# A change to a kernel

A Trainium2 kernel in raw Bass. Each change is traced through the code before it is run; then its result is given, and at the end why.

## The inputs

From the reference program:

~~~python
kernel_name = 'mk_audio_tower_d1_tok_audfeat512_r4_4b8731'
~~~

The reference program's inputs, by name, type and shape:

~~~text
x: float32 [32, 375, 128]
L0_tok_W: float32 [128, 128]
L0_tok_b: float32 [128]
L0_attn_Wu: float32 [384, 128]
L0_attn_bu: float32 [384]
L0_attn_Wv: float32 [384, 128]
L0_attn_bv: float32 [384]
L0_attn_Wo: float32 [128, 384]
L0_attn_bo: float32 [128]
L0_attn_Wp: float32 [128, 1]
L0_attn_bp: float32 [128]
L0_attn_Wl: float32 [3, 128, 128]
L0_attn_bl: float32 [3, 128]
L0_attn_Wr: float32 [384, 128]
L0_attn_br: float32 [384]
L0_ffn_Wg: float32 [128, 8]
L0_ffn_bg: float32 [8]
L0_ffn_W1: float32 [8, 128, 512]
L0_ffn_b1: float32 [8, 512]
L0_ffn_W2: float32 [8, 512, 128]
L0_ffn_b2: float32 [8, 128]
~~~

## The kernel

This version passes the check below. Parts that the changes do not touch are left out, as marked.

~~~python
from contextlib import ExitStack
import concourse.bass as bass
from concourse import mybir
F32 = mybir.dt.float32
F32R = mybir.dt.float32r
I32 = mybir.dt.int32
U32 = mybir.dt.uint32
ALU = mybir.AluOpType
ACT = mybir.ActivationFunctionType
P = 128
B, L, D = 32, 375, 128
K = 128
LO = L - K + 1
HALF = LO // 2
NB = 2
TOK = NB * LO
T = B // NB
PAIRS = T // 2
CH = 384
MC = CH // P
NE, FF = 8, 512
FC = FF // P
GROUPS = TOK // HALF
LN_EPS = 1e-5
SKEW = LO + HALF
LAGS = 512
Q = 64
QG = 4
GR = CH // QG
IT, GI = NE, GR // NE
M_TOK, M_L0, M_R, M_UVG, M_END = 0, 128, 512, 896, 1672
UVG = 2 * CH + NE
C_TOKB, C_WP, C_BP, C_BL, C_BR, C_BO, C_B2, C_END = 0, 1, 2, 3, 6, 9, 10, 18
def build(nc, x, feat, mats, wo, cols, rows, b1, w1, w2, out):
    h_dram = nc.dram_tensor("h_dram", [T, P, TOK], F32).ap()
    u_dram = nc.dram_tensor("u_dram", [T, P, MC, TOK], F32).ap()
    lag_dram = nc.dram_tensor("lag_dram", [CH, LAGS], F32).ap()
    o_dram = nc.dram_tensor("o_dram", [CH, B, LO], F32).ap()
    comb_dram = nc.dram_tensor("comb_dram", [2, NE * GROUPS, HALF], F32).ap()
    with ExitStack() as ctx:
        def sem(name):
            return ctx.enter_context(nc.semaphore(name))
        def in_sbuf(stack):
            return lambda name, shape, dt=F32: stack.enter_context(nc.sbuf_tensor(name, shape, dt))
        bank = [ctx.enter_context(nc.psum_tensor(f"bank{i}", [P, 512], F32)) for i in range(8)]
        sb = in_sbuf(ctx)
        wo_sb = sb("wo_sb", [P, MC, P])
        col_sb = sb("col_sb", [P, C_END])
        row_sb = sb("row_sb", [1, UVG])
# ... lines 50 to 63 left out
        r_ms = lb("r_ms", [P, LAGS])
        r_rms = lb("r_rms", [P, LAGS])
        w_layer = lb("w_layer", [P, P])
        b_layer = lb("b_layer", [P, 1])
        r_inv = lb("r_inv", [P, LAGS])
        r_g = lb("r_g", [P, LAGS])
        lag_sb = lb("lag_sb", [P, MC, LAGS])
        featT = lb("featT", [P, B])
        coef = lb("coef", [P, 3, B])
        pw = lb("pw", [P, 8, B])
        den = lb("den", [P, 7, B])
        tok_bias = lb("tok_bias", [P, 1])
        ee = [lb(f"ee{s}", [P, NB, LO - 1]) for s in range(2)]
        lag_stack.close()
        w1_hi = sb("w1_hi", [P, NE, FF], F32R)
        w1_lo = sb("w1_lo", [P, NE, FF], F32R)
        early = ExitStack()
        eb = in_sbuf(early)
        V = eb("V", [HALF, CH, 2, B])
        first = ExitStack()
        fb = in_sbuf(first)
        iota_i = fb("iota_i", [P, GROUPS, NE], I32)
        xt = [fb(f"xt{s}", [P, NB, L]) for s in range(2)]
        tn = [fb(f"tn{s}", [P, 3, NB]) for s in range(2)]
        sc = [fb(f"sc{s}", [P, NB, L]) for s in range(2)]
        ht = [fb(f"ht{s}", [P, TOK]) for s in range(2)]
        sq1 = [fb(f"sq1{s}", [P, TOK]) for s in range(2)]
        xc1 = [fb(f"xc1{s}", [P, TOK]) for s in range(2)]
        spread = [fb(f"spread{s}", [HALF, GROUPS, HALF]) for s in range(2)]
        rs_v, rs_y, rs_t = (fb(n, [HALF, 2 * GROUPS]) for n in ("rs_v", "rs_y", "rs_t"))
        rs_half = fb("rs_half", [HALF, 2 * GROUPS], I32)
        xn1 = [fb(f"xn1{s}", [P, TOK]) for s in range(2)]
        hl1 = [[fb(f"hl1{par}{s}", [P, 2, TOK], F32R) for s in range(2)] for par in range(2)]
        ut = [fb(f"ut{s}", [P, MC, TOK]) for s in range(2)]
        uvg_hi = fb("uvg_hi", [P, UVG], F32R)
        uvg_lo = fb("uvg_lo", [P, UVG], F32R)
        mat_sb = fb("mat_sb", [P, M_END])
        first.close()
        third = ExitStack()
        hb = in_sbuf(third)
        TR = 6
        skew = [hb(f"skew{r}", [P, QG, Q + Q + SKEW]) for r in range(TR)]
        ot = [hb(f"ot{q}", [P, 4, LO]) for q in range(3)]
        vst = [hb(f"vst{q}", [HALF, 16, 2, B]) for q in range(3)]
        w1_raw = hb("w1_raw", [P, FF])
        b1_raw = row_sb[:, 0:FF]
        third.close()
        early.close()
        w2_hi = sb("w2_hi", [P, NE, FF], F32R)
        w2_lo = sb("w2_lo", [P, NE, FF], F32R)
        w2_raw = [sb(f"w2_raw{k}", [P, FF]) for k in range(2)]
        uu0, hh0 = sb("uu0", [P, MC, TOK]), sb("hh0", [P, TOK])
        uu = [uu0, sb("uu1", [P, MC, TOK])]
        oo = [sb(f"oo{s}", [P, MC, TOK]) for s in range(2)]
        hh = [hh0, sb("hh1", [P, TOK])]
        h2 = [sb(f"h2{s}", [P, TOK]) for s in range(2)]
        centre_r = sb("centre_r", [P, P], F32R)
        mean_r = sb("mean_r", [P, P], F32R)
        h2_hi = sb("h2_hi", [P, TOK], F32R)
        h2_lo = sb("h2_lo", [P, TOK], F32R)
        sq2 = sb("sq2", [P, TOK])
        sq2_hi = sb("sq2_hi", [P, TOK], F32R)
        sq2_lo = sb("sq2_lo", [P, TOK], F32R)
        lnv2 = sb("lnv2", [P, TOK])
        y02 = sb("y02", [P, TOK])
        ys2 = sb("ys2", [P, TOK])
        nt2 = sb("nt2", [P, TOK])
        xn2 = sb("xn2", [P, TOK])
        hl3 = [sb(f"hl3{s}", [P, 2, TOK], F32R) for s in range(2)]
        lg = sb("lg", [HALF, GROUPS, NE])
        top = sb("top", [HALF, GROUPS, 8])
        topi = sb("topi", [HALF, GROUPS, 8], U32)
        topf = sb("topf", [HALF, GROUPS, 8])
        turn = sb("turn", [P, 1])
        gap = sb("gap", [HALF, GROUPS])
        ed = sb("ed", [HALF, GROUPS])
        es = sb("es", [HALF, GROUPS])
        pr = sb("pr", [HALF, 2, GROUPS])
        oh = sb("oh", [HALF, 2, GROUPS, NE])
        comb = sb("comb", [HALF, NE, GROUPS])
        cT = sb("cT", [NE * GROUPS, HALF])
        cb = [sb(f"cb{s}", [P, NE, TOK]) for s in range(2)]
        NR = 4
        hid_hi = [sb(f"hid_hi{r}", [P, TOK], F32R) for r in range(NR)]
        hid_lo = [sb(f"hid_lo{r}", [P, TOK], F32R) for r in range(NR)]
        scaled = [sb(f"scaled{r}", [P, TOK]) for r in range(2)]
        acc = [sb(f"acc{s}", [P, TOK]) for s in range(2)]
        wo_in = sem("wo_in")
# ... lines 152 to 158 left out
        lag_add, lag_inv, lag_g, lag_mm = sem("lag_add"), sem("lag_inv"), sem("lag_g"), sem("lag_mm")
        lag_out, lag_stored = sem("lag_out"), sem("lag_stored")
        x_in = [sem(f"x_in{s}") for s in range(2)]
        conv_steps, conv_done = sem("conv_steps"), sem("conv_done")
# ... lines 163 to 165 left out
        hi_done, lo_done = sem("hi_done"), sem("lo_done")
        stored1 = [sem(f"stored1{s}") for s in range(2)]
        uv_mm, uv_act = sem("uv_mm"), sem("uv_act")
        u_stored = [sem(f"u_stored{s}") for s in range(2)]
        skew_in = [sem(f"skew_in{r}") for r in range(TR)]
        v_staged = sem("v_staged")
# ... lines 172 to 190 left out
        H_CR, XN_CR, XC_CR, UV_CR, UM_CR, EV_CR, W_CR, DMA_CR = 4, 2, 2, 4, 14, 4, 1, 16
        RS = 12
        def m(a, n):
            return mat_sb[:, a:a + n]
        def col(c):
            return col_sb[:, c:c + 1]
        block = ctx.enter_context(nc.Block())
        @block.sync
        def _(sp):
            for s in range(2):
                sp.sem_inc(stored1[s], DMA_CR)
                sp.sem_inc(u_stored[s], DMA_CR)
            for q in range(3):
                sp.sem_inc(o_stored[q], DMA_CR)
            sp.dma_start(mat_sb[:], mats).then_inc(mats_in, 16)
            sp.dma_start(wo_sb[:], wo).then_inc(wo_in, 16)
# ... lines 207 to 211 left out
            def store_h(g):
                for s in range(2):
                    t = 2 * g + s
                    sp.wait_ge(h_done, H_CR + 2 * t + 2)
                    sp.dma_start(h_dram[bass.ds(t, 1)].rearrange("a p n -> (a p) n"), ht[s][:]).then_inc(stored1[s], 16)
            with sp.Fori(0, PAIRS - 1) as g:
                for s in range(2):
                    t = 2 * g + s
                    sp.wait_ge(conv_done, 2 * t + 2)
                    sp.dma_start(xt[s][:], x[:, bass.ds(NB * (t + 2), NB), :]).then_inc(x_in[s], 16)
                store_h(g)
            store_h(PAIRS - 1)
            sp.wait_ge(lag_out, MC)
            sp.dma_start(lag_dram.rearrange("(m p) n -> p m n", p=P), lag_sb[:]).then_inc(lag_stored, 16)
            sp.wait_ge(lag_stored, 16)
            def load_skew(g, r):
                if r % 4 == 0:
                    n, width, dst = Q, SKEW + Q, skew[r % TR][0:Q, :, Q:Q + SKEW + Q]
                else:
                    n, width = Q // 2, SKEW + Q + Q // 2
                    dst = skew[r % TR][Q:Q + n, :, 0:width]
                src = bass.AP(lag_dram.tensor, lag_dram.offset + QG * g * LAGS, [[1, n], [LAGS, QG], [1, width]])
                sp.dma_start(dst, src).then_inc(skew_in[r % TR], 16)
            def load_w1(e):
                sp.dma_start(w1_raw[:], w1[:, bass.ds(e, 1)].rearrange("p a n -> p (a n)")).then_inc(w1_in, 16)
                sp.dma_start(b1_raw, b1[bass.ds(e, 1), :]).then_inc(w1_in, 16)
            def load_w2(i):
                for k in range(2):
                    sp.dma_start(w2_raw[k][:], w2[:, bass.ds(2 * i - NE + k, 1)].rearrange("p a n -> p (a n)")
                                 ).then_inc(w2_in[k], 16)
            o_groups = o_dram.rearrange("(n q c) b l -> n (c b) q l", q=4, c=QG)
            sp.wait_ge(lo_done, T)
            for s in range(2):
                sp.wait_ge(stored1[s], DMA_CR + 16 * PAIRS)
            for r in range(TR):
                if r == 4:
                    for s in range(2):
                        sp.wait_ge(u_stored[s], DMA_CR + 16 * PAIRS)
                    sp.wait_ge(uv_mm, UM_CR + 7 * T)
                load_skew(r, r)
            load_w1(0)
            def toeplitz(i, more, second=False):
                for q in range(3):
                    if second and q == 1:
                        sp.wait_ge(v_staged, 12)
                        if not isinstance(i, int):
                            sp.wait_ge(w2_lo_done, 2 * i - NE + W_CR)
                        load_w2(i)
                    for r in range(4 * q, 4 * q + 4):
                        if more or r < GI - TR:
                            g = GI * i + r
                            sp.wait_ge(toep_mm, g + 1)
                            load_skew(g + TR, (r + TR) % GI)
                    sp.wait_ge(toep_out, EV_CR + GI * i + 4 * q + 4)
                    sp.dma_start(o_groups[bass.ds(3 * i + q, 1)].rearrange("a p q l -> (a p) q l"), ot[q][:]
                                 ).then_inc(o_stored[q], 16)
                if more:
                    sp.wait_ge(w1_mm, i + 1)
                    load_w1(i + 1)
            def load_uh(t, s):
                sp.dma_start(uu[s][:], u_dram[bass.ds(t, 1)].rearrange("a p m n -> (a p) m n")).then_inc(uoh_in[s], 16)
                sp.dma_start(hh[s][:], h_dram[bass.ds(t, 1)].rearrange("a p n -> (a p) n")).then_inc(uoh_in[s], 16)
            def load_o(t, s):
                for c in range(MC):
                    sp.dma_start(oo[s][:, c].rearrange("p (b l) -> p b l", b=NB),
                                 o_dram[P * c:P * c + P, bass.ds(NB * t, NB), :]).then_inc(uoh_in[s], 16)
# ... lines 278 to 284 left out
            for q in range(3):
                sp.wait_ge(o_stored[q], DMA_CR + 16 * IT)
            def load_uoh(t, s):
                load_uh(t, s)
                load_o(t, s)
            def spread_comb(t, s, i):
                if not (isinstance(t, int) and t < 2):
                    sp.wait_ge(scaled_done, NE * (t - 1))
                sp.wait_ge(cT_done, t + 1)
                sp.dma_start(comb_dram[s], cT[:]).then_inc(comb_stored[s], 16)
                sp.wait_ge(comb_stored[s], 16 * i + 16)
                flat = bass.AP(comb_dram.tensor, comb_dram.offset + s * NE * TOK, [[0, P], [1, NE * TOK]])
                sp.dma_start(cb[s][:].rearrange("p e n -> p (e n)"), flat).then_inc(cb_in[s], 16)
# ... lines 298 to 302 left out
            def tiles(i, prep_last, load):
                for s in range(2):
                    t = 2 * i + s
                    if load:
                        sp.wait_ge(att_done, t + 1)
                        sp.wait_ge(h2_done, t + 1)
                        load_uoh(t + 2, s)
                    if s == 0 or prep_last:
                        spread_comb(t + 1, 1 - s, i if s == 0 else i + 1)
                    sp.wait_ge(added, NE * t + NE)
                    sp.dma_start(out[:, bass.ds(t, 1), :].rearrange("p a n -> p (a n)"), acc[s][:]
                                 ).then_inc(out_stored[s], 16)
            tiles(0, True, True)
            with sp.Fori(1, PAIRS - 1) as i:
                tiles(i, True, True)
            tiles(PAIRS - 1, False, False)
            for s in range(2):
                sp.wait_ge(out_stored[s], 16 * PAIRS)
        @block.gpsimd
        def _(pool):
# ... lines 323 to 331 left out
            pool.affine_select(out=ident[:], in_=ident[:], compare_op=ALU.not_equal, fill=1.0,
                               base=0, pattern=[[-1, P]], channel_multiplier=1).then_inc(consts, 1)
            pool.iota(idx_i[:], pattern=[[-1, LAGS]], base=LO - 1, channel_multiplier=0).then_inc(iota_done, 1)
            pool.iota(iota_i[:], pattern=[[0, GROUPS], [1, NE]], base=0, channel_multiplier=0).then_inc(iota_done, 1)
            def scale_h(g):
                for s in range(2):
                    t = 2 * g + s
                    pool.wait_ge(conv_done, 2 * t + 2)
                    pool.wait_ge(stored1[s], 16 * g + DMA_CR)
                    pool.wait_ge(xc_done, t + 1)
                    pool.tensor_tensor(ht[s][:].rearrange("p (b l) -> p b l", b=NB), sc[s][:, :, K - 1:L],
                                       tn[s][:, 2].unsqueeze(2).to_broadcast([P, NB, LO]), ALU.mult
                                       ).then_inc(h_done, 2)
            def stage_layer(l):
                pool.wait_ge(lag_h, l + 1)
                pool.tensor_copy(w_layer[:], mat_sb[:, bass.ds(P * l + M_L0, P)]).then_inc(lag_staged, 1)
                pool.tensor_copy(b_layer[:], col_sb[:, bass.ds(l + C_BL, 1)]).then_inc(lag_staged, 1)
            def pair(g, par, ahead=True):
                pool.wait_ge(rs_steps, RS * g + RS)
                for s in range(2):
                    rstd = rs_y[:, GROUPS * s:GROUPS * s + GROUPS].unsqueeze(2).to_broadcast([HALF, GROUPS, HALF])
                    diag = ident[0:HALF, 0:HALF].unsqueeze(1).to_broadcast([HALF, GROUPS, HALF])
                    pool.tensor_tensor(spread[s][:], diag, rstd, ALU.mult).then_inc(spread_done, 1)
                if ahead:
                    scale_h(g + 1)
                for s in range(2):
                    t = 2 * g + s
                    pool.wait_ge(xn_done, XN_CR + t + 1)
                    if not isinstance(g, int) or g > 0:
                        pool.wait_ge(uv_mm, 14 * g)
                    pool.tensor_tensor(hl1[par][s][:, 0], xn1[s][:], one_col[:].to_broadcast([P, TOK]), ALU.add
                                       ).then_inc(hi_done, 1)
            pool.wait_ge(mats_in, 16)
            pool.wait_ge(cols_in, 32)
            scale_h(0)
            scale_h(1)
            pair(0, 0, False)
            with pool.Fori(0, 3) as j:
                stage_layer(j)
                pair(2 * j + 1, 1)
                pair(2 * j + 2, 0)
            pair(PAIRS - 1, 1, False)
            pool.wait_ge(uv_act, UV_CR + 7 * T)
            for s in range(2):
                pool.wait_ge(u_stored[s], DMA_CR + 16 * PAIRS)
                pool.wait_ge(stored1[s], DMA_CR + 16 * PAIRS)
            def stage_v(i, first):
                for q in range(3):
                    if not first:
                        pool.wait_ge(toep_mm, GI * i + 4 * q + 4 - GI)
                    pool.tensor_copy(vst[q][:], V[:, bass.ds(48 * i + 16 * q, 16)]).then_inc(v_staged, 1)
            stage_v(0, True)
            with pool.Fori(1, IT) as i:
                stage_v(i, False)
            def gated(t, s, i):
                pool.wait_ge(uoh_in[s], 80 * (i + 1))
                for c in range(MC):
                    pool.tensor_tensor(uu[s][:, c], uu[s][:, c], oo[s][:, c], ALU.mult).then_inc(y_done, 1)
            def low_h2(t, s):
                pool.wait_ge(h2_hi_done, t + 1)
                pool.tensor_tensor(h2_lo[:], h2[s][:], h2_hi[:].bitcast(F32), ALU.subtract).then_inc(h2_lo_done, 1)
            def low_sq(t):
                pool.wait_ge(sq2_done, t + 1)
                pool.tensor_tensor(sq2_lo[:], sq2[:], sq2_hi[:].bitcast(F32), ALU.subtract).then_inc(sq2_lo_done, 1)
            def experts(t, s, i, more, first, prep=True):
                for e in range(NE):
                    if prep and e == 0:
                        low_sq(t + 1)
                    if more and e == NE - 1:
                        low_h2(t + 2, s)
                    pool.wait_ge(scaled_done, NE * t + e + 1)
                    if e == 0:
                        if not first:
                            pool.wait_ge(out_stored[s], 16 * i)
                        src = h2[s]
                    else:
                        pool.wait_ge(added, NE * t + e)
                        src = acc[s]
                    pool.tensor_tensor(acc[s][:], src[:], scaled[e % 2][:], ALU.add).then_inc(added, 1)
                    if e == 4 and more:
                        gated(t + 2, s, i + 1)
            gated(0, 0, 0)
            low_h2(0, 0)
            low_sq(0)
            gated(1, 1, 0)
            low_h2(1, 1)
            for s in range(2):
                experts(s, s, 0, True, True)
            with pool.Fori(1, PAIRS - 1) as i:
                for s in range(2):
                    experts(2 * i + s, s, i, True, False)
            for s in range(2):
                experts(T - 2 + s, s, PAIRS - 1, False, False, s == 0)
        @block.tensor
        def _(pe):
            def split_product(ps, w_hi_, w_lo_, a_hi, a_lo, start, stop):
                pe.matmul(ps, w_hi_, a_hi, start=start, stop=False)
                pe.matmul(ps, w_hi_, a_lo, start=False, stop=False)
                return pe.matmul(ps, w_lo_, a_hi, start=False, stop=stop)
# ... lines 431 to 434 left out
            NET = RB[1]
# ... lines 436 to 440 left out
            HU = UVG // 2
            for k in range(2):
                pe.matmul(UV[k][:, 0:HU], centre[:], m(M_UVG + k * HU, HU), start=True, stop=False)
                pe.matmul(UV[k][:, 0:HU], row_mean[:], row_sb[:, k * HU:(k + 1) * HU],
                          start=False, stop=True).then_inc(fold_mm, 1)
            def net_ms(l):
                pe.wait_ge(lag_sq, l + 1)
                pe.matmul(NET[:, 0:LAGS], mean_mat[:], r_sq[:], start=True, stop=True).then_inc(lag_ms, 1)
            def net_layer(l, g):
                pe.wait_ge(lag_g, l + 1)
                pe.wait_ge(lag_staged, 2 * l + 2)
                pe.wait_ge(xn_done, XN_CR + 2 * g + 2)
                pe.matmul(NET[:, 0:LAGS], w_layer[:], r_g[:], start=True, stop=True).then_inc(lag_mm, 1)
            def net_last():
                pe.wait_ge(lag_g, 4)
                pe.wait_ge(xn_done, XN_CR + T)
                for c in range(MC):
                    pe.matmul(bank[c][:, 0:LAGS], m(M_R + P * c, P), r_g[:], start=True, stop=True).then_inc(lag_r, 1)
            def centred(g):
                for s in range(2):
                    t = 2 * g + s
                    pe.wait_ge(h_done, H_CR + 2 * t + 2)
                    pe.wait_ge(xc_copied, t + 1)
                    pe.matmul(XC1[s][:, 0:TOK], centre[:], ht[s][:], start=True, stop=True).then_inc(xc_done, 1)
            def variance(g):
                for s in range(2):
                    t = 2 * g + s
                    pe.wait_ge(sq_done, t + 1)
                    for q in range(GROUPS):
                        c = GROUPS * s + q
                        mm = pe.matmul(RB[0][0:HALF, c:c + 1], sq1[s][:, HALF * q:HALF * q + HALF], mean_mat[:, 0:1],
                                       start=True, stop=True)
                    mm.then_inc(var_done, 1)
            def spread_rstd(g, copied=None):
                for s in range(2):
                    t = 2 * g + s
                    pe.wait_ge(spread_done, t + 1)
                    if s == 1 and copied is not None:
                        pe.wait_ge(lag_copied, copied)
                    for q in range(GROUPS):
                        mm = pe.matmul(RB[s][:, HALF * q:HALF * q + HALF], mean_mat[0:HALF, :], spread[s][:, q],
                                       start=True, stop=True)
                    mm.then_inc(rb_done, 1)
            def project(g, par, ahead=True, net=None, last=False, copied=None):
                for k in range(14):
                    if ahead and k == 8:
                        centred(g + 2)
                    if ahead and k == 10:
                        variance(g + 2)
                    if not last and k == 3:
                        spread_rstd(g + 1, copied)
                    if net is not None and k == 7:
                        net_layer(net, g + 1)
                    if net is not None and k == 9:
                        net_ms(net + 1)
                    if last and k == 2:
                        net_last()
                    s, c = k // 7, k % 7
                    t = 2 * g + s
                    hi, lo = hl1[par][s][:, 0], hl1[par][s][:, 1]
                    if c == 0:
                        pe.wait_ge(hi_done, t + 1)
                        pe.wait_ge(lo_done, t + 1)
                    pe.wait_ge(uv_act, 7 * t + c + 1)
                    ps = UV[(14 * par + k) % 4]
                    if c < MC:
                        split_product(ps[:, 0:TOK], uvg_hi[:, P * c:P * c + P], uvg_lo[:, P * c:P * c + P],
                                      hi, lo, True, True).then_inc(uv_mm, 1)
                    else:
                        q = c - MC
                        th, tl = hi[:, HALF * q:HALF * q + HALF], lo[:, HALF * q:HALF * q + HALF]
                        pe.matmul(ps[0:HALF, 0:CH], th, uvg_hi[:, CH:2 * CH], start=True, stop=False)
                        pe.matmul(ps[0:HALF, 0:CH], th, uvg_lo[:, CH:2 * CH], start=False, stop=False)
                        pe.matmul(ps[0:HALF, 0:CH], tl, uvg_hi[:, CH:2 * CH], start=False, stop=True
                                  ).then_inc(uv_mm, 1)
            net_ms(0)
            centred(0)
            variance(0)
            centred(1)
            spread_rstd(0, 1)
            variance(1)
            pe.wait_ge(tau_done, 1)
            pe.wait_ge(fold_lo, 3)
            with pe.Fori(0, 3) as j:
                project(2 * j, 0, copied=j + 1)
                project(2 * j + 1, 1, net=j)
            project(PAIRS - 2, 0, ahead=False, copied=4)
            project(PAIRS - 1, 1, ahead=False, last=True)
            pe.wait_ge(uv_act, UV_CR + 7 * T)
            pe.wait_ge(lag_out, MC)
            def toeplitz(i):
                for r in range(GI):
                    if r == GI // 2:
                        pe.wait_ge(w1_in, 32 * i + 32)
                        pe.wait_ge(w1_lo_done, i + W_CR)
                        pe.matmul(bank[4][:], centre[:], w1_raw[:], start=True, stop=False)
                        pe.matmul(bank[4][:], row_mean[:], b1_raw, start=False, stop=True).then_inc(w1_mm, 1)
                    pe.wait_ge(skew_ready, GI * i + r + 1)
                    pe.wait_ge(toep_out, GI * i + r + 1)
                    if r % 4 == 0:
                        pe.wait_ge(v_staged, 3 * i + r // 4 + 1)
                    ps = bank[r % 4]
                    for k in range(2):
                        for c in range(QG):
                            mm = pe.matmul(ps[32 * c:32 * c + 32, 0:LO],
                                           vst[r // 4][:, QG * (r % 4) + c, k, :],
                                           skew[r % TR][0:HALF, c, Q + HALF * k:Q + HALF * k + LO],
                                           start=k == 0, stop=k == 1, skip_group_check=True)
                    mm.then_inc(toep_mm, 1)
            with pe.Fori(0, IT) as i:
                toeplitz(i)
            pe.wait_ge(toep_out, EV_CR + GR)
            pe.wait_ge(w1_lo_done, W_CR + NE)
            pe.wait_ge(wo_in, 16)
            UP, DOWN, ATT, XC = bank[0:4], bank[4:6], bank[6], bank[7]
            def prep_att(t, s):
                if not (isinstance(t, int) and t < 1):
                    pe.wait_ge(cT_done, t)
                for c in range(MC):
                    pe.wait_ge(y_done, MC * t + c + 1)
                    mm = pe.matmul(ATT[:, 0:TOK], wo_sb[:, c], uu[s][:, c], start=c == 0, stop=c == MC - 1)
                mm.then_inc(att_done, 1)
            def prep_xc(t, s):
                if not (isinstance(t, int) and t < 1):
                    pe.wait_ge(xn2_done, t)
                if isinstance(t, int) and t == 0:
                    pe.wait_ge(exact_done, 2)
                pe.wait_ge(h2_hi_done, t + 1)
                pe.matmul(XC[:, 0:TOK], centre_r[:], h2_hi[:], start=True, stop=False)
                pe.wait_ge(h2_lo_done, t + 1)
                pe.matmul(XC[:, 0:TOK], centre_r[:], h2_lo[:], start=False, stop=True).then_inc(xc2, 1)
            def prep_var(t):
                pe.wait_ge(sq2_hi_done, t + 1)
                pe.matmul(ATT[:, 0:TOK], mean_r[:], sq2_hi[:], start=True, stop=False)
                pe.wait_ge(sq2_lo_done, t + 1)
                pe.matmul(ATT[:, 0:TOK], mean_r[:], sq2_lo[:], start=False, stop=True).then_inc(var2, 1)
            def prep_gate(t, s):
                pe.wait_ge(hi2, t + 1)
                pe.wait_ge(lo2, t + 1)
                for q in range(GROUPS):
                    th = hl3[s][:, 0, HALF * q:HALF * q + HALF]
                    tl = hl3[s][:, 1, HALF * q:HALF * q + HALF]
                    ps = ATT[0:HALF, 2 * NE * q:2 * NE * q + 2 * NE]
                    pe.matmul(ps, th, gate_hl[:].rearrange("p k e -> p (k e)"), start=True, stop=False)
                    mm = pe.matmul(ps[:, 0:NE], tl, gate_hl[:, 0], start=False, stop=True)
                mm.then_inc(gate_mm, 1)
            def prep_turn(t):
                pe.wait_ge(comb_done, t + 1)
                pe.transpose(ATT[0:NE * GROUPS, 64:64 + HALF], comb[:].rearrange("p e g -> p (e g)"),
                             ident[0:HALF, 0:HALF]).then_inc(combT, 1)
            def down(t, k):
                e, f = k // FC, k % FC
                j = NE * FC * t + k
                pe.wait_ge(hid_l, j + 1)
                if f == 0 and not (isinstance(t, int) and t == 0 and e < 2):
                    pe.wait_ge(scaled_done, NE * t + e - 1)
                w = slice(P * f, P * f + P)
                mm = split_product(DOWN[e % 2][:, 0:TOK], w2_hi[:, e, w], w2_lo[:, e, w],
                                   hid_hi[k % NR][:], hid_lo[k % NR][:], f == 0, f == FC - 1)
                mm.then_inc(down_mm, 1)
            def up(t, k, s):
                e, f = k // FC, k % FC
                if not (isinstance(t, int) and t == 0 and k < 4):
                    pe.wait_ge(hid_l, NE * FC * t + k - 3)
                split_product(UP[k % 4][:, 0:TOK], w1_hi[:, e, P * f:P * f + P], w1_lo[:, e, P * f:P * f + P],
                              hl3[s][:, 0], hl3[s][:, 1], True, True).then_inc(up_mm, 1)
            LAG = 3
            def tile(t, s, prep=True, first=False):
                d = 2 if first else 0
                for k in range(NE * FC):
# ... lines 611 to 626 left out
                    if k >= LAG:
                        down(t, k - LAG)
                    elif not first:
                        down(t - 1, NE * FC + k - LAG)
            prep_att(0, 0)
# ... lines 632 to 637 left out
            tile(1, 1)
            with pe.Fori(1, PAIRS - 1) as i:
                for s in range(2):
                    tile(2 * i + s, s)
            tile(T - 2, 0)
            tile(T - 1, 1, prep=False)
            for k in range(NE * FC - LAG, NE * FC):
                down(T - 1, k)
        @block.scalar
        def _(act):
            act.sem_inc(uv_act, UV_CR)
            act.sem_inc(toep_out, EV_CR)
            act.wait_ge(cols_in, 32)
            act.wait_ge(z_done, 1)
            act.wait_ge(coef_steps, 1)
            UV, NET = bank[4:8], bank[3]
            act.activation(coef[:, 0], UV[2][:, 0:B], ACT.Sigmoid, bias=tok_bias[:], scale=0.1).then_inc(tau_done, 1)
            HU = UVG // 2
            act.wait_ge(iota_done, 3)
            act.activation(r_h[:], idx_f[:], ACT.Identity, bias=col(C_BP), scale=col(C_WP)).then_inc(lag_h, 1)
            act.wait_ge(lag_h, 1)
            act.activation(r_sq[:], r_h[:], ACT.Square).then_inc(lag_sq, 1)
            for k in range(2):
                act.wait_ge(fold_mm, k + 1)
                act.activation(uvg_hi[:, k * HU:(k + 1) * HU], UV[k][:, 0:HU], ACT.Copy).then_inc(fold_hi, 1)
            act.activation(gate_hl[:, 0], UV[1][:, HU - NE:HU], ACT.Copy).then_inc(fold_hi, 1)
            def square(g, s):
                t = 2 * g + s
                act.wait_ge(xc_done, XC_CR + t + 1)
                act.wait_ge(xn_done, t + 1)
                act.activation(sq1[s][:], bank[s][:, 0:TOK], ACT.Square).then_inc(sq_done, 1)
                act.activation(xc1[s][:], bank[s][:, 0:TOK], ACT.Copy).then_inc(xc_copied, 1)
            def rms(l):
                act.wait_ge(lag_copied, l + 1)
                act.activation(r_rms[:], r_ms[:], ACT.Sqrt).then_inc(lag_rms, 1)
            def project(g, par, ahead=True, net=None, last=False):
                for k in range(14):
                    if ahead and k in (9, 9):
                        [square(g + 2, n) for n in range(2) if (9, 9)[n] == k]
                    if net is not None and k == 7:
                        act.wait_ge(lag_mm, net + 1)
                        act.activation(r_h[:], NET[:, 0:LAGS], ACT.Identity, bias=b_layer[:]).then_inc(lag_h, 1)
                        act.wait_ge(lag_h, net + 2)
                        act.activation(r_sq[:], r_h[:], ACT.Square).then_inc(lag_sq, 1)
                    if last and k == 4:
                        for c in range(MC):
                            act.wait_ge(lag_r, c + 1)
                            act.activation(lag_sb[:, c], bank[c][:, 0:LAGS], ACT.Identity, bias=col(C_BR + c)
                                           ).then_inc(lag_out, 1)
                    s, c = k // 7, k % 7
                    t = 2 * g + s
                    ps = UV[(14 * par + k) % 4]
                    if c == 0:
                        act.wait_ge(u_stored[s], 16 * g + DMA_CR)
                    act.wait_ge(uv_mm, UM_CR + 7 * t + c + 1)
                    if c < MC:
                        act.activation(ut[s][:, c], ps[:, 0:TOK], ACT.Silu).then_inc(uv_act, 1)
                    else:
                        q = c - MC
                        act.activation(V[:, :, q % 2, bass.ds(NB * t + q // 2, 1)].rearrange("p c a -> p (c a)"),
                                       ps[0:HALF, 0:CH], ACT.Silu).then_inc(uv_act, 1)
                    if c == MC:
                        act.wait_ge(uv_act, UV_CR + 7 * t + MC)
                        act.dma_start(u_dram[bass.ds(t, 1)].rearrange("a p m n -> (a p) m n"), ut[s][:]
                                      ).then_inc(u_stored[s], 16)
            for s in range(2):
                square(0, s)
            rms(0)
            for s in range(2):
                square(1, s)
            with act.Fori(0, 3) as j:
                project(2 * j, 0)
                project(2 * j + 1, 1, net=j)
                rms(j + 1)
            project(PAIRS - 2, 0, ahead=False)
            project(PAIRS - 1, 1, ahead=False, last=True)
            def widen(i, r):
                b = skew[r % TR]
                act.wait_ge(skew_in[r % TR], 16 * (2 * i + r // TR) + 16)
                act.activation(b[Q + 32:P, :, 0:SKEW + Q], b[Q:Q + 32, :, 32:SKEW + Q + 32], ACT.Copy
                               ).then_inc(skew_wide, 1)
            def toeplitz(i, more, second=False):
                for r in range(GI):
                    if r % 4 == 0:
                        act.wait_ge(o_stored[r // 4], 16 * i + DMA_CR)
                    act.wait_ge(toep_mm, GI * i + r + 1)
                    act.activation(ot[r // 4][:, r % 4, ::-1], bank[r % 4][:, 0:LO], ACT.Copy).then_inc(toep_out, 1)
                    if r % 2 == 1:
                        if r + AHEAD < GI:
                            widen(i, r + AHEAD)
                        elif more:
                            widen(i + 1, r + AHEAD - GI)
                    if r == GI // 2:
                        act.wait_ge(w1_mm, i + 1)
                        act.activation(w1_hi[:, bass.ds(i, 1)].rearrange("p a n -> p (a n)"), bank[4][:], ACT.Copy
                                       ).then_inc(w1_hi_done, 1)
                    if second and r in (8, 10):
                        k = (r - 8) // 2
                        act.wait_ge(w2_in[k], 16 * (i - IT // 2) + 16)
                        act.activation(w2_hi[:, bass.ds(2 * i - NE + k, 1)].rearrange("p a n -> p (a n)"), w2_raw[k][:],
                                       ACT.Copy).then_inc(w2_hi_done, 1)
            for s in range(2):
                act.wait_ge(u_stored[s], DMA_CR + 16 * PAIRS)
            AHEAD = 4
            widen(0, 1)
            widen(0, 3)
            with act.Fori(0, IT // 2) as i:
                toeplitz(i, True)
            with act.Fori(IT // 2, IT - 1) as i:
                toeplitz(i, True, True)
            toeplitz(IT - 1, False, True)
            ATT, XC = bank[6], bank[7]
            def prep_h2_hi(t, s):
                act.wait_ge(h2_done, t + 1)
                act.activation(h2_hi[:], h2[s][:], ACT.Copy).then_inc(h2_hi_done, 1)
            def prep_sq(t):
                act.wait_ge(xc2, t + 1)
                act.activation(sq2_hi[:], XC[:, 0:TOK], ACT.Square).then_inc(sq2_hi_done, 1)
                if not (isinstance(t, int) and t < 1):
                    act.wait_ge(sq2_lo_done, t)
                act.activation(sq2[:], XC[:, 0:TOK], ACT.Square).then_inc(sq2_done, 1)
            def prep_rstd(t):
                act.wait_ge(var2, t + 1)
                act.activation(lnv2[:], ATT[:, 0:TOK], ACT.Ln, bias=eps_col[:]).then_inc(ln2, 1)
                act.wait_ge(ln2, t + 1)
                if not (isinstance(t, int) and t < 1):
                    act.wait_ge(xn2_done, t)
                act.activation(y02[:], lnv2[:], ACT.Exp, scale=-0.5).then_inc(y0s, 1)
                act.wait_ge(y0s, t + 1)
                act.activation(ys2[:], y02[:], ACT.Square).then_inc(yss, 1)
            def prep_hi(t, s):
                act.wait_ge(xn2_done, t + 1)
                if not (isinstance(t, int) and t < 2):
                    act.wait_ge(up_mm, NE * FC * (t - 1))
                act.activation(hl3[s][:, 0], xn2[:], ACT.Copy, bias=1.0).then_inc(hi2, 1)
            def prep_exp(t):
                act.wait_ge(gate_steps, 2 * t + 2)
                act.activation(ed[:], gap[:], ACT.Exp).then_inc(gap_exp, 1)
            def tile(t, s, prep, first=False):
                d = 2 if first else 0
                for k in range(NE * FC):
# ... lines 779 to 792 left out
                    act.wait_ge(up_mm, j + 1)
                    if not (isinstance(t, int) and t == 0 and k < NR):
                        act.wait_ge(down_mm, j - NR + 1)
                    act.activation(hid_hi[k % NR][:], bank[k % 4][:, 0:TOK], ACT.Relu).then_inc(hid_h, 1)
# ... lines 797 to 804 left out
            tile(1, 1, True)
            with act.Fori(1, PAIRS - 1) as i:
                for s in range(2):
                    tile(2 * i + s, s, True)
# ... lines 809 to 811 left out
        def _(dve):
# ... lines 813 to 822 left out
            def step(ins):
                nonlocal n
                n += 1
                ins.then_inc(coef_steps, 1)
                dve.wait_ge(coef_steps, n)
            dve.wait_ge(tau_done, 1)
            tau = coef[:, 0]
            step(dve.tensor_tensor(pw[:, 1], tau, tau, ALU.mult))
            step(dve.tensor_scalar(den[:, 0], tau, 1.0, None, ALU.add))
            for j in range(1, 7):
                step(dve.scalar_tensor_tensor(den[:, j], pw[:, j], 1.0, den[:, j - 1], ALU.add, ALU.mult))
                step(dve.tensor_tensor(pw[:, j + 1], pw[:, j], pw[:, j], ALU.mult))
            step(dve.tensor_scalar(coef[:, 1], pw[:, 7], -1.0, None, ALU.mult))
            step(dve.reciprocal(coef[:, 2], den[:, 6]))
            def net_copy(l):
                dve.wait_ge(lag_ms, l + 1)
                dve.tensor_copy(r_ms[:], bank[3][:, 0:LAGS]).then_inc(lag_copied, 1)
            def net_norm(l):
                dve.wait_ge(lag_rms, l + 1)
                dve.tensor_scalar(r_rms[:], r_rms[:], 1e-8, None, ALU.add).then_inc(lag_add, 1)
                dve.wait_ge(lag_add, l + 1)
                dve.reciprocal(r_inv[:], r_rms[:]).then_inc(lag_inv, 1)
                dve.wait_ge(lag_inv, l + 1)
                dve.scalar_tensor_tensor(r_g[:], r_h[:], 0.0, r_inv[:], ALU.max, ALU.mult).then_inc(lag_g, 1)
# ... lines 847 to 864 left out
            def rstd1(g):
                dve.wait_ge(var_done, 2 * g + 2)
                n = 0
                def step(ins):
                    nonlocal n
                    n += 1
                    ins.then_inc(rs_steps, 1)
                    dve.wait_ge(rs_steps, RS * g + n)
                step(dve.tensor_scalar(rs_v[:], bank[2][0:HALF, 0:2 * GROUPS], LN_EPS, None, ALU.add))
                step(dve.tensor_scalar(rs_half[:], rs_v[:].bitcast(I32), 1, None, ALU.arith_shift_right))
                step(dve.tensor_scalar(rs_y[:].bitcast(I32), rs_half[:], -1.0, float(0x5F3759DF), ALU.mult, ALU.add))
                for _ in range(3):
# ... lines 877 to 879 left out
                assert n == RS
            def norm1(g, par):
                for s in range(2):
                    t = 2 * g + s
# ... lines 884 to 888 left out
                for s in range(2):
                    t = 2 * g + s
                    dve.wait_ge(hi_done, t + 1)
                    dve.scalar_tensor_tensor(hl1[par][s][:, 1], xn1[s][:], 1.0, hl1[par][s][:, 0].bitcast(F32),
                                             ALU.add, ALU.subtract).then_inc(lo_done, 1)
            conv(0)
            HU = UVG // 2
# ... lines 896 to 905 left out
            with dve.Fori(0, 3) as j:
# ... lines 907 to 913 left out
                net_copy(j + 1)
            rstd1(PAIRS - 1)
            norm1(PAIRS - 1, 1)
            net_norm(3)
            def toeplitz(i, second=False):
                for r in range(GI):
                    b = skew[r % TR]
                    if r % 2 == 0:
                        dve.wait_ge(skew_in[r % TR], 16 * (2 * i + r // TR) + 16)
                    if r % 4 == 2:
                        dve.tensor_copy(b[Q + 32:P, :, 0:SKEW + Q], b[Q:Q + 32, :, 32:SKEW + Q + 32]
                                        ).then_inc(skew_wide2, 1)
                        dve.wait_ge(skew_wide2, GI // 4 * i + r // 4 + 1)
                    if r % 4 == 0:
                        ins = dve.tensor_copy(b[Q:P, :, Q:Q + SKEW], b[0:Q, :, 2 * Q:2 * Q + SKEW])
                    else:
                        if r % 2 == 1:
                            dve.wait_ge(skew_wide, GI // 2 * i + (r + 1) // 2)
                        ins = dve.tensor_copy(b[0:Q, :, Q:Q + SKEW], b[Q:P, :, 0:SKEW])
                    ins.then_inc(skew_ready, 1)
                    if r == GI // 2 + 2:
                        dve.wait_ge(w1_hi_done, i + 1)
                        w = bass.ds(i, 1)
                        dve.tensor_tensor(w1_lo[:, w].rearrange("p a n -> p (a n)"), bank[4][:],
                                          w1_hi[:, w].rearrange("p a n -> p (a n)").bitcast(F32), ALU.subtract
                                          ).then_inc(w1_lo_done, 1)
                if second:
                    for k in range(2):
                        e = 2 * i - NE + k
                        w = bass.ds(e, 1)
                        dve.wait_ge(w2_hi_done, e + 1)
                        dve.tensor_tensor(w2_lo[:, w].rearrange("p a n -> p (a n)"), w2_raw[k][:],
                                          w2_hi[:, w].rearrange("p a n -> p (a n)").bitcast(F32), ALU.subtract
                                          ).then_inc(w2_lo_done, 1)
# ... lines 948 to 951 left out
            ATT, XC = bank[6], bank[7]
            def prep_h2(t, s, i):
                dve.wait_ge(att_done, t + 1)
                dve.wait_ge(uoh_in[s], 80 * (i + 1))
                if not (isinstance(t, int) and t < 2):
                    dve.wait_ge(added, NE * (t - 2) + 1)
                dve.scalar_tensor_tensor(h2[s][:], ATT[:, 0:TOK], col(C_BO), hh[s][:], ALU.add, ALU.add
                                         ).then_inc(h2_done, 1)
            def prep_nt(t):
                dve.wait_ge(yss, t + 1)
                dve.scalar_tensor_tensor(nt2[:], ATT[:, 0:TOK], LN_EPS, ys2[:], ALU.add, ALU.mult).then_inc(nt2_done, 1)
            def prep_w(t):
                dve.wait_ge(nt2_done, t + 1)
                dve.scalar_tensor_tensor(nt2[:], nt2[:], -3.0, y02[:], ALU.add, ALU.mult).then_inc(w2s, 1)
            def prep_xn(t):
                dve.wait_ge(w2s, t + 1)
                if not (isinstance(t, int) and t < 1):
                    dve.wait_ge(lo2, t)
                dve.scalar_tensor_tensor(xn2[:], XC[:, 0:TOK], -0.5, nt2[:], ALU.mult, ALU.mult).then_inc(xn2_done, 1)
            def prep_lo(t, s):
                dve.wait_ge(hi2, t + 1)
                dve.scalar_tensor_tensor(hl3[s][:, 1], xn2[:], 1.0, hl3[s][:, 0].bitcast(F32), ALU.add, ALU.subtract
                                         ).then_inc(lo2, 1)
            G_A = 2
            route_steps, top_steps = sem("route_steps"), sem("top_steps")
            def prep_top(t):
                dve.wait_ge(gate_mm, t + 1)
                parts = ATT[0:HALF, 0:2 * NE * GROUPS].rearrange("p (g k e) -> p g k e", k=2, e=NE)
                dve.tensor_copy(lg[:], parts[:, :, 0]).then_inc(lg_high, 1)
                dve.wait_ge(lg_high, t + 1)
                dve.tensor_tensor(lg[:], parts[:, :, 1], lg[:], ALU.add).then_inc(gate_steps, 1)
                dve.wait_ge(gate_steps, G_A * t + 1)
                dve.memset(turn[:], 0.0)
                for g in range(GROUPS):
                    dve.max(top[:, g], lg[:, g]).then_inc(top_steps, 1)
            def prep_index(t):
                dve.wait_ge(top_steps, 8 * t + GROUPS)
                dve.memset(turn[:], 0.0)
                for g in range(GROUPS):
                    dve.max_index(topi[:, g], top[:, g], lg[:, g]).then_inc(top_steps, 1)
                dve.tensor_tensor(gap[:], top[:, :, 1], top[:, :, 0], ALU.subtract).then_inc(gate_steps, 1)
            def prep_comb(t):
                S = 8
                def bc(v):
                    return v.unsqueeze(2).to_broadcast([HALF, GROUPS, NE])
                dve.wait_ge(top_steps, 8 * t + 8)
                dve.tensor_copy(topf[:], topi[:]).then_inc(route_steps, 1)
                dve.wait_ge(gap_exp, t + 1)
                dve.tensor_scalar(es[:], ed[:], 1.0, None, ALU.add).then_inc(route_steps, 1)
                dve.wait_ge(route_steps, S * t + 2)
                dve.reciprocal(pr[:, 0], es[:]).then_inc(route_steps, 1)
# ... lines 1003 to 1009 left out
                dve.wait_ge(route_steps, S * t + 8)
                if not (isinstance(t, int) and t < 1):
                    dve.wait_ge(combT, t)
                dve.tensor_tensor(comb[:].rearrange("p e g -> p g e"), oh[:, 0], oh[:, 1], ALU.add).then_inc(comb_done, 1)
            def prep_turn(t):
                dve.wait_ge(combT, t + 1)
                dve.tensor_copy(cT[:], ATT[0:NE * GROUPS, 64:64 + HALF]).then_inc(cT_done, 1)
            def scale(t, e, s, i):
                dve.wait_ge(down_mm, NE * FC * t + FC * e + FC)
                dve.wait_ge(cb_in[s], 16 * i + 16)
                if not (isinstance(t, int) and t == 0 and e < 2):
                    dve.wait_ge(added, NE * t + e - 1)
                dve.scalar_tensor_tensor(scaled[e % 2][:], bank[4 + e % 2][:, 0:TOK], col(C_B2 + e), cb[s][:, e],
                                         ALU.add, ALU.mult).then_inc(scaled_done, 1)
            def tile(t, s, i, prep=True, first=False):
                d = 2 if first else 0
                for k in range(NE * FC):
# ... lines 1027 to 1054 left out
                    dve.wait_ge(hid_h, j + 1)
                    if not (isinstance(t, int) and t == 0 and k < NR):
                        dve.wait_ge(down_mm, j - NR + 1)
                    dve.scalar_tensor_tensor(hid_lo[k % NR][:], bank[k % 4][:, 0:TOK], 0.0,
                                             hid_hi[k % NR][:].bitcast(F32), ALU.max, ALU.subtract
                                             ).then_inc(hid_l, 1)
                    if k % FC == 3:
                        if k > 4:
                            scale(t, k // FC - 1, s, i)
                        elif not first:
                            scale(t - 1, NE - 1, 1 - s, i if s == 1 else i - 1)
            prep_h2(0, 0, 0)
# ... lines 1067 to 1071 left out
            tile(1, 1, 0)
            with dve.Fori(1, PAIRS - 1) as i:
                for s in range(2):
                    tile(2 * i + s, s, i)
            tile(T - 2, 0, PAIRS - 1)
            tile(T - 1, 1, PAIRS - 1, prep=False)
            scale(T - 1, NE - 1, 1, PAIRS - 1)
def kernel(**inputs):
    import numpy as np
# ... lines 1081 to 1083 left out
    def lay(v):
        return np.ascontiguousarray(v)
    def by_part(v):
        return v.reshape(-1, P).T
    arrays = {
        "x_t": lay(a["x"].transpose(2, 0, 1)),
        "feat": lay(a["x"][:, -1, :].T),
        "mats": lay(np.concatenate(
            [a["L0_tok_W"].T, *(w.T for w in a["L0_attn_Wl"]), a["L0_attn_Wr"].T, a["L0_attn_Wu"].T,
             a["L0_attn_Wv"].T, a["L0_ffn_Wg"]], axis=1)),
        "wo": lay(a["L0_attn_Wo"].T.reshape(MC, P, P).transpose(1, 0, 2)),
        "cols": lay(np.concatenate(
            [by_part(a[n]) for n in ("L0_tok_b", "L0_attn_Wp", "L0_attn_bp", "L0_attn_bl", "L0_attn_br",
                                     "L0_attn_bo", "L0_ffn_b2")], axis=1)),
        "rows": lay(np.concatenate([a["L0_attn_bu"], a["L0_attn_bv"], a["L0_ffn_bg"]])[None]),
        "b1": lay(a["L0_ffn_b1"]),
        "w1": lay(a["L0_ffn_W1"].transpose(1, 0, 2)),
# ... lines 1101 to 1103 left out
    aps = [nc.dram_tensor(n, v.shape, mybir.dt.from_np(v.dtype), kind="ExternalInput").ap() for n, v in arrays.items()]
    out = nc.dram_tensor("out_t", [P, T, TOK], F32, kind="ExternalOutput").ap()
# ... lines 1106 to 1109 left out
~~~

## The check

Each version is built for the chip and then run in the instruction-level simulator with its race detector on. The run must end, and the outputs must be finite and agree with the reference within bounds. A version can fail by a data race, a semaphore race, a deadlock, NaN or inf, wrong values, a read of memory that it has not written, or a refusal by the build. The simulator fills memory that was never written with NaN and refuses most reads of bytes that still belong to an earlier tile.

## Change 1, to the kernel above

~~~diff
--- before.py
+++ after.py
@@ -104,8 +104,8 @@
         TR = 6
         skew = [hb(f"skew{r}", [P, QG, Q + Q + SKEW]) for r in range(TR)]
         ot = [hb(f"ot{q}", [P, 4, LO]) for q in range(3)]
+        w1_raw = hb("w1_raw", [P, FF])
         vst = [hb(f"vst{q}", [HALF, 16, 2, B]) for q in range(3)]
-        w1_raw = hb("w1_raw", [P, FF])
         b1_raw = row_sb[:, 0:FF]
         third.close()
         early.close()
@@ -372,9 +372,7 @@
                 pair(2 * j + 2, 0)
             pair(PAIRS - 1, 1, False)
             pool.wait_ge(uv_act, UV_CR + 7 * T)
-            for s in range(2):
-                pool.wait_ge(u_stored[s], DMA_CR + 16 * PAIRS)
-                pool.wait_ge(stored1[s], DMA_CR + 16 * PAIRS)
+            pool.wait_ge(lag_out, MC)
             def stage_v(i, first):
                 for q in range(3):
                     if not first:
@@ -481,19 +479,19 @@
                         mm = pe.matmul(RB[s][:, HALF * q:HALF * q + HALF], mean_mat[0:HALF, :], spread[s][:, q],
                                        start=True, stop=True)
                     mm.then_inc(rb_done, 1)
-            def project(g, par, ahead=True, net=None, last=False, copied=None):
+            def project(g, par, ahead=True, net=None, last=False, copied=None, spread_next=True):
                 for k in range(14):
                     if ahead and k == 8:
                         centred(g + 2)
                     if ahead and k == 10:
                         variance(g + 2)
-                    if not last and k == 3:
+                    if spread_next and k == 3:
                         spread_rstd(g + 1, copied)
                     if net is not None and k == 7:
                         net_layer(net, g + 1)
                     if net is not None and k == 9:
                         net_ms(net + 1)
-                    if last and k == 2:
+                    if last and k == 10:
                         net_last()
                     s, c = k // 7, k % 7
                     t = 2 * g + s
@@ -524,8 +522,8 @@
             with pe.Fori(0, 3) as j:
                 project(2 * j, 0, copied=j + 1)
                 project(2 * j + 1, 1, net=j)
-            project(PAIRS - 2, 0, ahead=False, copied=4)
-            project(PAIRS - 1, 1, ahead=False, last=True)
+            project(PAIRS - 2, 0, ahead=False, copied=4, last=True)
+            project(PAIRS - 1, 1, ahead=False, spread_next=False)
             pe.wait_ge(uv_act, UV_CR + 7 * T)
             pe.wait_ge(lag_out, MC)
             def toeplitz(i):
@@ -679,7 +677,7 @@
                         act.activation(r_h[:], NET[:, 0:LAGS], ACT.Identity, bias=b_layer[:]).then_inc(lag_h, 1)
                         act.wait_ge(lag_h, net + 2)
                         act.activation(r_sq[:], r_h[:], ACT.Square).then_inc(lag_sq, 1)
-                    if last and k == 4:
+                    if last and k == 12:
                         for c in range(MC):
                             act.wait_ge(lag_r, c + 1)
                             act.activation(lag_sb[:, c], bank[c][:, 0:LAGS], ACT.Identity, bias=col(C_BR + c)
@@ -709,8 +707,8 @@
                 project(2 * j, 0)
                 project(2 * j + 1, 1, net=j)
                 rms(j + 1)
-            project(PAIRS - 2, 0, ahead=False)
-            project(PAIRS - 1, 1, ahead=False, last=True)
+            project(PAIRS - 2, 0, ahead=False, last=True)
+            project(PAIRS - 1, 1, ahead=False)
             def widen(i, r):
                 b = skew[r % TR]
                 act.wait_ge(skew_in[r % TR], 16 * (2 * i + r // TR) + 16)
~~~

### Trace

1. The hunks in order.
   - Allocation: `w1_raw` moves in front of the three `vst` buffers in the `third` stack, which aliases the `first` stack.
   - Pool: the waits on `u_stored[s]` and `stored1[s]` before `stage_v` go, and `pool.wait_ge(lag_out, MC)` comes in.
   - PE `project`: a new parameter `spread_next=True` replaces `not last`. `net_last()` moves from k == 2 to k == 10.
   - PE calls: `last=True` moves from pair 7 to pair 6, and pair 7 gets `spread_next=False`. Banks 0 to 3 and `lag_r` are touched.
   - ACT `project`: the read of banks 0 to 2 into `lag_sb` moves from k == 4 to k == 12.
   - ACT calls: `last=True` moves from pair 7 to pair 6. `lag_out` is touched.

2. Constants: LO=248, HALF=124, TOK=496, T=16, PAIRS=8, GROUPS=4, SKEW=372. Bytes per partition from the base just after `V`, unpadded, for `first`: iota_i to 128, xt to 6128, tn to 6176, sc to 12176, ht to 16144, sq1 to 20112, xc1 to 24080, spread to 28048, rs to 28176, xn1 to 32144, hl1 to 48016, ut to 59920, uvg_hi to 63024, uvg_lo to 66128, mat_sb to 72816. For `third`: six skew of 8000 reach 48000, and three ot of 3968 reach 59904. Before, vst took 59904 to 72192 and w1_raw ran to 74240. Now w1_raw takes 59904 to 61952 and vst takes 61952 to 74240. The end stays at 74240, so space does not change.

3. Does a Pool write into `vst` still reach `ut`, whose last store was covered by the removed `u_stored` wait? ut ends at 59920, or about 59968 if each buffer is padded to 32 bytes. vst now starts at 61952. The old vst[0] did cover the last 16 bytes of ut[1]; the new one misses by about 2 KiB. `ht` ends near 16 KB, so the `stored1` wait guarded nothing that vst covers.

4. What does vst cover now? The rest of uvg_hi, uvg_lo and mat_sb. PE reads uvg in pair 7, and each ACT evacuation waits `uv_mm, UM_CR + 7 * t + c + 1`. Pool waits `uv_act, UV_CR + 7 * T`, so every product is complete. mat_sb columns M_R are read by `net_last`; `lag_r`, then `lag_out` at 3, put that read before Pool's write. Pool's own `stage_layer` reads reach PE through `lag_staged`, far earlier. The newly covered tail of mat_sb (columns from 1516) is read by the PE fold at the start. V itself is covered by `uv_act`. These close.

5. `w1_raw` now lies on the end of ut[1] and on uvg_hi. Who orders `load_w1(0)`? SP issues it after the loop over r. At r == 4 that loop waits `u_stored[s]` at 16 + 128 = 144 for both s, then `uv_mm` at 14 + 112 = 126. The first finishes the DMA reads of ut; the second finishes all reads of uvg_hi by PE, since matmuls complete in program order. DVE's read of uvg_hi for the low part precedes through `pe.wait_ge(fold_lo, 3)`. The start value of `uv_mm` is in unprinted lines. A credit of 14 fits Pool's `14 * g` wait and ACT's `UM_CR + ...`.

6. Does the removal strip Pool of an order it needs later? Pool's later writes are uu, h2_lo, sq2_lo and acc. Those buffers start at V's base and end near 154.5 KB, while w1_raw begins at 98304 + 59904 = 158208, so the swap meets no later buffer. For acc over the old ht and neighbours, SP waits `stored1` before any load_skew; then skew_in, skew_ready and toep_mm carry that order to Pool. `ot` over ut is written by ACT, which keeps its own `u_stored` waits.

7. PE `spread_rstd`: it was issued in every project except pair 7. Pair 6 now has last=True but keeps the default spread_next=True, so `spread_rstd(7, 4)` still runs at k == 3. Pair 7 passes False. No spread is lost or added, and `rb_done` counts the same.

8. Can PE hang at k == 10 of pair 6? `net_last` waits `lag_g` 4 and `xn_done` XN_CR + 16.
   - `xn_done`: DVE runs `rstd1(7)`, which needs var_done 16. `variance(7)` was issued in project(5) at k == 10. The squares for pair 7 are in ACT's project(5) at k == 9.
   - Pool `pair(7)` makes spread after rs_steps 96, and PE has already issued spread_rstd(7) at k == 3. Then norm1(7) can proceed.
   - `lag_g` 4 comes from `net_norm(3)` after norm1(7), whose printed tail needs hi_done 16. Pool waits `uv_mm, 14 * g` = 98, which is 84 real products, pairs 0 to 5. PE finished those before pair 6, since hl1[1] was last used by pair 5. No product of pair 6 is awaited.
   - `lag_rms` 4 is ACT's rms(3), before its project(6). It needs lag_copied 4, from net_ms(3) in project(5) at k == 9.
   Part of norm1 is not printed; its printed waits close no cycle.

9. ACT at k == 12 of pair 6 waits lag_r 1 to 3, which PE issues before its own k = 10 product. Could PE wait on ACT in between? PE at k = 10 needs uv_act for k = 6 under four credits, and ACT reaches k = 9 freely. Once PE passes net_last it gives lag_r. The distance of two slots is the old one. No cycle.

10. Banks: net_last overwrites banks 0, 1 and 2 in full. Banks 0 and 1 were last read by ACT's `square(7)`, which precedes var_done and so xn_done 16. Bank 2 was last read by rstd1(7) and norm1(7), covered by xn_done 16. In pair 7 `ahead=False` and `spread_next=False` leave banks 0 to 3 unwritten, and UV uses banks 4 to 7. ACT reads bank c only after lag_r c + 1, while PE has moved to another bank. PE's toeplitz keeps `pe.wait_ge(lag_out, MC)` before bank 0. These accesses stay apart.

11. An earlier `lag_out` lets SP reach lag_dram and load_skew sooner, while pair 7 projects. load_skew(0..3) writes 0 to 32000, over xt through most of xn1. SP first waits `lo_done, T` and both `stored1`. lo_done 16 follows the last reads of xn1 by Pool (hi_done) and DVE, and spread was read before rb_done. hl1 starts at 32144 or later, above skew[3]; skew[4] and skew[5] wait for uv_mm 126. DVE's early toeplitz copies stay inside loaded skew buffers.

12. Does `lag_sb`, written earlier, clash with its alias w1_hi or w1_lo? ACT writes w1_hi only after w1_mm, which needs w1_in. SP issues that load after `lag_stored` 16, and r_g's reader is finished by lag_out. Values of r_g are final at lag_g 4, so lag_sb is the same data. `lag_out` has only ACT's three increments, so the new Pool waiter can be met in one way only.

13. Weighing: no fault was found. The riskiest new access is the DMA into w1_raw over the tail of ut[1] and uvg_hi, closed by SP's `u_stored` and `uv_mm` waits at r == 4. Second is PE's wait inside pair 6, closed by Pool needing only `14 * g` = 98. The unprinted parts of norm1 leave a small doubt. The forecast is a pass.

Verdict before the run: it passes the check (chance of passing: 90 in 100).

### Result

The version passed the check.

## Why change 1 passed

A near version read memory that it had not written, or went out of bounds:

~~~text
RuntimeError: Attempt to read data for sbuf tensor ut1 (id: 64) accessed memory that's potentially conflicting with
  - vst0 (line 44, 
~~~

From that version to this one:

~~~diff
--- before.py
+++ after.py
@@ -105,6 +105,6 @@
         skew = [hb(f"skew{r}", [P, QG, Q + Q + SKEW]) for r in range(TR)]
         ot = [hb(f"ot{q}", [P, 4, LO]) for q in range(3)]
+        w1_raw = hb("w1_raw", [P, FF])
         vst = [hb(f"vst{q}", [HALF, 16, 2, B]) for q in range(3)]
-        w1_raw = hb("w1_raw", [P, FF])
         b1_raw = row_sb[:, 0:FF]
         third.close()
~~~

Placement decides it. By the printed shapes, unpadded and counted from the end of `V`, `ut` ends at 59920 and the three `ot` end at 59904. Whatever is allocated next therefore covers the last 16 bytes of `ut[1]`.

In the near version that was `vst[0]`. Pool fills it after only `uv_act` and `lag_out`, and neither waits for ACT's DMA that stores `ut[1]` to `u_dram`. The message names exactly this pair, `ut1` and `vst0`. The kernel before the change had the same overlap; there Pool's `pool.wait_ge(u_stored[s], DMA_CR + 16 * PAIRS)` protected it.

Here `w1_raw` takes 59904 to 61952 and `vst` starts at 61952, clear of `ut`. The first writer of `w1_raw` is SP's `load_w1(0)`. It follows `sp.wait_ge(u_stored[s], DMA_CR + 16 * PAIRS)`, which is 144, at `r == 4`, and then `sp.wait_ge(uv_mm, UM_CR + 7 * T)` for `uvg_hi`.

`vst` now lies on `uvg_hi`, `uvg_lo` and `mat_sb`. Their last readers are ordered before Pool by `uv_act` at its full count and by `lag_out`.

The rule comes from the code and the message. It agrees with the Trainium skill on DMA: data is finished with only at the full completion count.

The trace in hindsight. The forecast was right. Steps 3 to 5 decided it: the 16-byte overlap, the move of `vst` to 61952, and SP's two waits before `load_w1(0)`.

Step 6 has two false places. "For acc over the old ht" is wrong: by the printed shapes `acc` lies 52164 to 56132 past the end of `V`, over `ut`, while `ht` is at 12176 to 16144, under `cb`. "Those buffers start at V's base" is wrong too: `uu0` starts 36864 bytes past it.

Step 10 gives a wrong chain for bank 1: the last read in `square(7)` is the Copy into `xc1`, which comes after the last increment of `sq_done`, so `var_done` does not cover it. That `xn_done` 16 covers it rests on a wait for `xc_copied` in the part of `norm1` that is not printed.

Step 5 assumed the start value of `uv_mm`, step 8 rested on a partly printed `norm1`, and step 12 on lag buffers partly left out. The pass settles the doubt about a cycle at `net_last` in the simulator; a chip was not run.

To carry over. When a wait is removed before the first write of a buffer in reused memory, add up byte ranges from the printed shapes to see whose tail the buffer covers, and check that the new occupant's first writer, a DMA included, still waits for the old reader's full completion count.
